# Overlap of the first attention phase's prologue with the tokenizer loop on VectorE, ScalarE and TensorE, and the place of attention B's output projection in the TensorE order

A Trainium2 kernel in raw Bass, reviewed for correctness before it was run.

## The reference

~~~python
import numpy as np
import jax
import jax.numpy as jnp
def _softmax(x, axis=-1):
    return jax.nn.softmax(x, axis=axis)
def _gelu(x):
    return jax.nn.gelu(x, approximate=True)
def _silu(x):
    return jax.nn.silu(x)
def _sigmoid(x):
    return jax.nn.sigmoid(x)
def _layernorm(x, axis=-1, eps=1e-05):
    m = jnp.mean(x, axis=axis, keepdims=True)
    v = jnp.var(x, axis=axis, keepdims=True)
    return (x - m) / jnp.sqrt(v + eps)
def _scatter_add(tgt, idx, src, axis=0):
    return tgt.at[idx].add(src)
def _segment_sum(src, seg, n):
    return jax.ops.segment_sum(src, seg, n)
kernel_name = 'mk_vit_tower_d2_tok_img768_r4_a18938'
def setup_inputs(seed: int=0):
    np.random.seed(seed)
    _w = jnp.asarray
    def _rec_inputs():
        import jax
        import jax.numpy as jnp
        _rk = jax.random.key(seed)
        x = 7.57192e-06 + 1.00007 * jax.random.normal(jax.random.fold_in(_rk, 1), (64, 96, 96, 3), jnp.float32)
        return x
    x = _rec_inputs()
    def _L0_tok_setup():
        import jax, jax.numpy as jnp
        import numpy as np
        PATCH = 16
        DIM = 192
        EPS = 0.001
        def _shifts(x):
            zw = jnp.zeros_like(x[:, :, :1, :])
            right = jnp.concatenate([zw, x[:, :, :-1, :]], axis=2)
            left = jnp.concatenate([x[:, :, 1:, :], zw], axis=2)
            zh = jnp.zeros_like(x[:, :1, :, :])
            down = jnp.concatenate([zh, x[:, :-1, :, :]], axis=1)
            up = jnp.concatenate([x[:, 1:, :, :], zh], axis=1)
            return [right, left, down, up]
        def _patchify(x, p):
            b, H, W, C = x.shape
            hh, ww = (H // p, W // p)
            x = x.reshape(b, hh, p, ww, p, C)
            x = x.transpose(0, 1, 3, 2, 4, 5)
            return x.reshape(b, hh * ww, p * p * C)
        key = jax.random.key(seed)
        k1, k2 = jax.random.split(key)
        b, H, Wd, C = (64, 224, 224, 3)
        F = PATCH * PATCH * 5 * C
        x = jax.random.normal(k1, (b, H, Wd, C), dtype=jnp.float32)
        gamma = jnp.ones((F,), dtype=jnp.float32)
        beta = jnp.zeros((F,), dtype=jnp.float32)
        W = jax.random.normal(k2, (F, DIM), dtype=jnp.float32)
        bb = jnp.zeros((DIM,), dtype=jnp.float32)
        return {'x': x, 'gamma': gamma, 'beta': beta, 'W': W, 'b': bb}
    _L0_tok_all = _L0_tok_setup()
    _L0_tok_in = {k: v for k, v in _L0_tok_all.items() if k in ('gamma', 'beta', 'W', 'b')}
    del _L0_tok_all
    def _L0_attn_setup():
        import jax, jax.numpy as jnp
        import numpy as np
        FEATS = 192
        HEAD = 12
        HD = FEATS // HEAD
        B, N = (128, 197)
        key = jax.random.key(seed)
        k0, k1, k2 = jax.random.split(key, 3)
        x = jax.random.normal(k0, (B, N, FEATS), dtype=jnp.float32)
        W_qkv = jax.random.normal(k1, (HEAD, HD, 3 * HD), dtype=jnp.float32) * 0.05
        b_qkv = jnp.zeros((HEAD, 3 * HD), dtype=jnp.float32)
        W_out = jax.random.normal(k2, (FEATS, FEATS), dtype=jnp.float32) * 0.02
        b_out = jnp.zeros((FEATS,), dtype=jnp.float32)
        return {'x': x, 'W_qkv': W_qkv, 'b_qkv': b_qkv, 'W_out': W_out, 'b_out': b_out}
    _L0_attn_all = _L0_attn_setup()
    _L0_attn_in = {k: v for k, v in _L0_attn_all.items() if k in ('W_qkv', 'b_qkv', 'W_out', 'b_out')}
    del _L0_attn_all
    def _L0_ffn_setup():
        import jax, jax.numpy as jnp
        import numpy as np
        DIM = 192
        H = 12
        HD = 64
        SHARED = 2
        ROUTED = 2
        E_ROUTED = H - SHARED
        LN_EPS = 1e-05
        def _layernorm(x, w, b):
            m = x.mean(-1, keepdims=True)
            v = ((x - m) ** 2).mean(-1, keepdims=True)
            return (x - m) * jax.lax.rsqrt(v + LN_EPS) * w + b
        key = jax.random.key(seed)
        ks = jax.random.split(key, 12)
        B, N = (4, 512)
        s = 0.02
        return {'x': jax.random.normal(ks[0], (B, N, DIM), jnp.float32), 'qkv_w': jax.random.normal(ks[1], (DIM, 3 * H * HD), jnp.float32) * s, 'qkv_b': jnp.zeros((3 * H * HD,), jnp.float32), 'q_norm_w': jnp.ones((HD,), jnp.float32), 'q_norm_b': jnp.zeros((HD,), jnp.float32), 'k_norm_w': jnp.ones((HD,), jnp.float32), 'k_norm_b': jnp.zeros((HD,), jnp.float32), 'wg_w': jax.random.normal(ks[2], (DIM, E_ROUTED), jnp.float32) * s, 'wg0_w': jax.random.normal(ks[3], (DIM, 2), jnp.float32) * s, 'wg1_w': jax.random.normal(ks[4], (DIM, SHARED), jnp.float32) * s, 'proj_w': jax.random.normal(ks[5], (H * HD, DIM), jnp.float32) * s, 'proj_b': jnp.zeros((DIM,), jnp.float32)}
    _L0_ffn_all = _L0_ffn_setup()
    _L0_ffn_in = {k: v for k, v in _L0_ffn_all.items() if k in ('qkv_w', 'qkv_b', 'q_norm_w', 'q_norm_b', 'k_norm_w', 'k_norm_b', 'wg_w', 'wg0_w', 'wg1_w', 'proj_w', 'proj_b')}
    del _L0_ffn_all
    def _L1_attn_setup():
        import jax, jax.numpy as jnp
        import numpy as np
        DIM = 192
        HEADS = 12
        DIM_HEAD = 64
        INNER = HEADS * DIM_HEAD
        L = 64
        EPS = 1e-08
        key = jax.random.key(seed)
        k1, k2, k3, k4 = jax.random.split(key, 4)
        x = jax.random.normal(k1, (2, 1024, DIM), dtype=jnp.float32)
        w_qkv = jax.random.normal(k2, (3 * INNER, DIM), dtype=jnp.float32) * DIM ** (-0.5)
        w_out = jax.random.normal(k3, (DIM, INNER), dtype=jnp.float32) * INNER ** (-0.5)
        b_out = jax.random.normal(k4, (DIM,), dtype=jnp.float32) * 0.01
        scale = jnp.full((HEADS,), np.log2(L * L - L), dtype=jnp.float32)
        return {'x': x, 'w_qkv': w_qkv, 'w_out': w_out, 'b_out': b_out, 'scale': scale}
    _L1_attn_all = _L1_attn_setup()
    _L1_attn_in = {k: v for k, v in _L1_attn_all.items() if k in ('w_qkv', 'w_out', 'b_out', 'scale')}
    del _L1_attn_all
    def _L1_ffn_setup():
        import jax, jax.numpy as jnp
        import numpy as np
        N_EMBD = 192
        FULL_SIZE = 16 * N_EMBD
        K = 4 * N_EMBD
        B, T = (8, 256)
        def _topk_mask(ck, k):
            probs = jax.nn.softmax(ck, axis=-1)
            _, idx = jax.lax.top_k(probs, k)
            b = jnp.arange(probs.shape[0])[:, None]
            return jnp.zeros_like(probs).at[b, idx].set(1.0)
        key = jax.random.key(seed)
        k0, k1, k2, k3, k4 = jax.random.split(key, 5)
        s = lambda fan_in: 1.0 / np.sqrt(fan_in)
        return {'x': jax.random.normal(k0, (B, T, N_EMBD), dtype=jnp.float32), 'w1': jax.random.normal(k1, (N_EMBD // 16, N_EMBD), dtype=jnp.float32) * s(N_EMBD), 'w2': jax.random.normal(k2, (FULL_SIZE, N_EMBD // 16), dtype=jnp.float32) * s(N_EMBD // 16), 'w_mfc': jax.random.normal(k3, (FULL_SIZE, N_EMBD), dtype=jnp.float32) * s(N_EMBD), 'w_proj': jax.random.normal(k4, (N_EMBD, FULL_SIZE), dtype=jnp.float32) * s(FULL_SIZE)}
    _L1_ffn_all = _L1_ffn_setup()
    _L1_ffn_in = {k: v for k, v in _L1_ffn_all.items() if k in ('w1', 'w2', 'w_mfc', 'w_proj')}
    del _L1_ffn_all
    return {'x': x, 'L0_tok_gamma': _L0_tok_in['gamma'], 'L0_tok_beta': _L0_tok_in['beta'], 'L0_tok_W': _L0_tok_in['W'], 'L0_tok_b': _L0_tok_in['b'], 'L0_attn_W_qkv': _L0_attn_in['W_qkv'], 'L0_attn_b_qkv': _L0_attn_in['b_qkv'], 'L0_attn_W_out': _L0_attn_in['W_out'], 'L0_attn_b_out': _L0_attn_in['b_out'], 'L0_ffn_qkv_w': _L0_ffn_in['qkv_w'], 'L0_ffn_qkv_b': _L0_ffn_in['qkv_b'], 'L0_ffn_q_norm_w': _L0_ffn_in['q_norm_w'], 'L0_ffn_q_norm_b': _L0_ffn_in['q_norm_b'], 'L0_ffn_k_norm_w': _L0_ffn_in['k_norm_w'], 'L0_ffn_k_norm_b': _L0_ffn_in['k_norm_b'], 'L0_ffn_wg_w': _L0_ffn_in['wg_w'], 'L0_ffn_wg0_w': _L0_ffn_in['wg0_w'], 'L0_ffn_wg1_w': _L0_ffn_in['wg1_w'], 'L0_ffn_proj_w': _L0_ffn_in['proj_w'], 'L0_ffn_proj_b': _L0_ffn_in['proj_b'], 'L1_attn_w_qkv': _L1_attn_in['w_qkv'], 'L1_attn_w_out': _L1_attn_in['w_out'], 'L1_attn_b_out': _L1_attn_in['b_out'], 'L1_attn_scale': _L1_attn_in['scale'], 'L1_ffn_w1': _L1_ffn_in['w1'], 'L1_ffn_w2': _L1_ffn_in['w2'], 'L1_ffn_w_mfc': _L1_ffn_in['w_mfc'], 'L1_ffn_w_proj': _L1_ffn_in['w_proj']}
def reference(x, L0_tok_gamma, L0_tok_beta, L0_tok_W, L0_tok_b, L0_attn_W_qkv, L0_attn_b_qkv, L0_attn_W_out, L0_attn_b_out, L0_ffn_qkv_w, L0_ffn_qkv_b, L0_ffn_q_norm_w, L0_ffn_q_norm_b, L0_ffn_k_norm_w, L0_ffn_k_norm_b, L0_ffn_wg_w, L0_ffn_wg0_w, L0_ffn_wg1_w, L0_ffn_proj_w, L0_ffn_proj_b, L1_attn_w_qkv, L1_attn_w_out, L1_attn_b_out, L1_attn_scale, L1_ffn_w1, L1_ffn_w2, L1_ffn_w_mfc, L1_ffn_w_proj):
    import jax
    import jax.numpy as jnp
    def _L0_tok_ref(x, gamma, beta, W, b):
        import jax, jax.numpy as jnp
        import numpy as np
        PATCH = 16
        DIM = 192
        EPS = 0.001
        def _shifts(x):
            zw = jnp.zeros_like(x[:, :, :1, :])
            right = jnp.concatenate([zw, x[:, :, :-1, :]], axis=2)
            left = jnp.concatenate([x[:, :, 1:, :], zw], axis=2)
            zh = jnp.zeros_like(x[:, :1, :, :])
            down = jnp.concatenate([zh, x[:, :-1, :, :]], axis=1)
            up = jnp.concatenate([x[:, 1:, :, :], zh], axis=1)
            return [right, left, down, up]
        def _patchify(x, p):
            b, H, W, C = x.shape
            hh, ww = (H // p, W // p)
            x = x.reshape(b, hh, p, ww, p, C)
            x = x.transpose(0, 1, 3, 2, 4, 5)
            return x.reshape(b, hh * ww, p * p * C)
        x5 = jnp.concatenate([x] + _shifts(x), axis=-1)
        tokens = _patchify(x5, PATCH)
        mu = jnp.mean(tokens, axis=-1, keepdims=True)
        var = jnp.mean(jnp.square(tokens - mu), axis=-1, keepdims=True)
        ln = (tokens - mu) * jax.lax.rsqrt(var + EPS) * gamma + beta
        return jnp.einsum('bnf,fd->bnd', ln, W) + b
    def _L0_attn_ref(x, W_qkv, b_qkv, W_out, b_out):
        import jax, jax.numpy as jnp
        import numpy as np
        FEATS = 192
        HEAD = 12
        HD = FEATS // HEAD
        B, N = (128, 197)
        b, n, f = x.shape
        h, hd = (W_qkv.shape[0], W_qkv.shape[1])
        xh = x.reshape(b, n, h, hd)
        qkv = jnp.einsum('bnhd,hde->bnhe', xh, W_qkv) + b_qkv
        q, k, v = jnp.split(qkv, 3, axis=-1)
        scale = jnp.asarray(f, x.dtype) ** 0.5
        scores = jnp.einsum('bihd,bjhd->bhij', q, k) / scale
        p = jax.nn.softmax(scores, axis=-1)
        attn = jnp.einsum('bhij,bjhd->bihd', p, v)
        out = attn.reshape(b, n, f) @ W_out + b_out
        return out
    def _L0_ffn_ref(x, qkv_w, qkv_b, q_norm_w, q_norm_b, k_norm_w, k_norm_b, wg_w, wg0_w, wg1_w, proj_w, proj_b):
        import jax, jax.numpy as jnp
        import numpy as np
        DIM = 192
        H = 12
        HD = 64
        SHARED = 2
        ROUTED = 2
        E_ROUTED = H - SHARED
        LN_EPS = 1e-05
        def _layernorm(x, w, b):
            m = x.mean(-1, keepdims=True)
            v = ((x - m) ** 2).mean(-1, keepdims=True)
            return (x - m) * jax.lax.rsqrt(v + LN_EPS) * w + b
        B, N, C = x.shape
        scale = HD ** (-0.5)
        gates = jax.nn.softmax(x @ wg_w, axis=-1)
        _, idx = jax.lax.top_k(gates, ROUTED)
        mask = jax.nn.one_hot(idx, E_ROUTED, dtype=gates.dtype).sum(-2)
        rg = gates * mask
        denom = jnp.clip(rg.sum(-1, keepdims=True), jnp.finfo(rg.dtype).eps, None)
        routed_gates = rg / denom * ROUTED
        qkv = (x @ qkv_w + qkv_b).reshape(B, N, 3, H, HD)
        qkv = jnp.transpose(qkv, (2, 0, 3, 1, 4))
        q, k, v = (qkv[0], qkv[1], qkv[2])
        q = _layernorm(q, q_norm_w, q_norm_b)
        k = _layernorm(k, k_norm_w, k_norm_b)
        attn = jax.nn.softmax(jnp.einsum('bhqd,bhkd->bhqk', q * scale, k), axis=-1)
        o = jnp.einsum('bhqk,bhkd->bhqd', attn, v)
        o = jnp.transpose(o, (0, 2, 1, 3))
        shared_gates = jax.nn.softmax(x @ wg1_w, axis=-1) * SHARED
        w0 = jax.nn.softmax(x @ wg0_w, axis=-1) * 2.0
        shared_gates = w0[..., 0:1] * shared_gates
        routed_gates = w0[..., 1:2] * routed_gates
        masked_gates = jnp.concatenate([shared_gates, routed_gates], axis=-1)
        o = (masked_gates[..., None] * o).reshape(B, N, H * HD)
        return o @ proj_w + proj_b
    def _L1_attn_ref(x, w_qkv, w_out, b_out, scale):
        import jax, jax.numpy as jnp
        import numpy as np
        DIM = 192
        HEADS = 12
        DIM_HEAD = 64
        INNER = HEADS * DIM_HEAD
        L = 64
        EPS = 1e-08
        b, n, d = x.shape
        h, dh = (HEADS, DIM_HEAD)
        qkv = x @ w_qkv.T
        q, k, v = jnp.split(qkv, 3, axis=-1)
        q, k, v = (t.reshape(b, n, h, dh).transpose(0, 2, 1, 3) for t in (q, k, v))
        q = q * jax.lax.rsqrt(jnp.linalg.norm(q, axis=1, keepdims=True) + EPS)
        k = k * jax.lax.rsqrt(jnp.linalg.norm(k, axis=1, keepdims=True) + EPS)
        dots = jnp.einsum('bhid,bhjd->bhij', q, k)
        scores = jax.nn.softmax(dots / scale[:, None, None], axis=-1)
        out = jnp.einsum('bhij,bhjd->bhid', scores, v)
        out = out.transpose(0, 2, 1, 3).reshape(b, n, h * dh)
        return out @ w_out.T + b_out
    def _L1_ffn_ref(x, w1, w2, w_mfc, w_proj):
        import jax, jax.numpy as jnp
        import numpy as np
        N_EMBD = 192
        FULL_SIZE = 16 * N_EMBD
        K = 4 * N_EMBD
        B, T = (8, 256)
        def _topk_mask(ck, k):
            probs = jax.nn.softmax(ck, axis=-1)
            _, idx = jax.lax.top_k(probs, k)
            b = jnp.arange(probs.shape[0])[:, None]
            return jnp.zeros_like(probs).at[b, idx].set(1.0)
        pooled = x.mean(axis=1)
        ck = jax.nn.relu(pooled @ w1.T) @ w2.T
        mask = _topk_mask(ck, K)
        h = jnp.einsum('btd,fd->btf', x, w_mfc) * mask[:, None, :]
        h = jax.nn.relu(h)
        out = jnp.einsum('btf,ef->bte', h, w_proj)
        return out
    h = _L0_tok_ref(x, L0_tok_gamma, L0_tok_beta, L0_tok_W, L0_tok_b)
    h = h + _L0_attn_ref(_layernorm(h, axis=-1), L0_attn_W_qkv, L0_attn_b_qkv, L0_attn_W_out, L0_attn_b_out)
    h = h + _L0_ffn_ref(_layernorm(h, axis=-1), L0_ffn_qkv_w, L0_ffn_qkv_b, L0_ffn_q_norm_w, L0_ffn_q_norm_b, L0_ffn_k_norm_w, L0_ffn_k_norm_b, L0_ffn_wg_w, L0_ffn_wg0_w, L0_ffn_wg1_w, L0_ffn_proj_w, L0_ffn_proj_b)
    h = h + _L1_attn_ref(_layernorm(h, axis=-1), L1_attn_w_qkv, L1_attn_w_out, L1_attn_b_out, L1_attn_scale)
    h = h + _L1_ffn_ref(_layernorm(h, axis=-1), L1_ffn_w1, L1_ffn_w2, L1_ffn_w_mfc, L1_ffn_w_proj)
    return h
_drawn_inputs = setup_inputs
def setup_inputs(seed=0):
    import zlib
    import numpy as np
    out = dict(_drawn_inputs(seed))
    spreads = {'L0_tok_gamma': (1.0, 0.2),
     'L0_tok_beta': (0.0, 0.1),
     'L0_tok_b': (0.0, 0.8),
     'L0_attn_b_qkv': (0.0, 0.8),
     'L0_attn_b_out': (0.0, 0.8),
     'L0_ffn_qkv_b': (0.0, 0.8),
     'L0_ffn_q_norm_w': (1.0, 0.6),
     'L0_ffn_q_norm_b': (0.0, 0.8),
     'L0_ffn_k_norm_w': (1.0, 0.6),
     'L0_ffn_k_norm_b': (0.0, 2.0),
     'L0_ffn_proj_b': (0.0, 0.8),
     'L1_attn_scale': (11.977279663085938, 0.6)}
    factors = {'L0_attn_W_qkv': 8.0,
     'L0_attn_W_out': 8.0,
     'L0_ffn_qkv_w': 8.0,
     'L0_ffn_wg_w': 8.0,
     'L0_ffn_wg0_w': 8.0,
     'L0_ffn_wg1_w': 8.0,
     'L0_ffn_proj_w': 8.0,
     'L1_attn_w_qkv': 8.0,
     'L1_attn_w_out': 8.0,
     'L1_attn_b_out': 24.374,
     'L1_ffn_w1': 8.0,
     'L1_ffn_w2': 8.0,
     'L1_ffn_w_mfc': 8.0,
     'L1_ffn_w_proj': 8.0}
    for name, (base, spread) in spreads.items():
        noise = np.random.default_rng([zlib.crc32(name.encode()), seed]).standard_normal(out[name].shape)
        drawn = base * np.exp(spread * noise) if base else spread * noise
        out[name] = jnp.asarray(drawn.astype(out[name].dtype))
    for name, factor in factors.items():
        out[name] = (out[name] * factor).astype(out[name].dtype)
    return out
~~~

## The kernel before

This version passed the check below.

Parts that the change does not touch are left out, as marked.

~~~python
from contextlib import ExitStack
import numpy as np
import concourse.bass as bass
from concourse import mybir
F32 = mybir.dt.float32
F32R = mybir.dt.float32r
BF16 = mybir.dt.bfloat16
U32 = mybir.dt.uint32
ALU = mybir.AluOpType
ACT = mybir.ActivationFunctionType
AX = mybir.AxisListType
IMAGES, SIDE, CHANNELS, PATCH = 64, 96, 3, 16
DIM, HEADS = 192, 12
PER_SIDE = SIDE // PATCH
TOKENS = PER_SIDE * PER_SIDE
GROUP_IMAGES = 3
GT = GROUP_IMAGES * TOKENS
GROUPS = 22
IMAGES_LAID = GROUPS * GROUP_IMAGES
BATCHES = [2, 4, 4, 4, 4, 4]
WIN = PATCH + 2
SHIFTS = 5
WT = 8
WROWS = 128
FEATS = PATCH * PATCH * CHANNELS * SHIFTS
LO = 64
HID = 3072
HT = HID // 128
TOPK = 768
GATES = 14
MASKED = -1.0e30
# ... lines 32 to 34 left out
def build_in(nc, ins, out, ctx):
    def sem(name):
        return ctx.enter_context(nc.semaphore(name))
# ... lines 38 to 66 left out
    QC = 2304 + GATES
    QD = 2304
# ... lines 69 to 76 left out
    bank = [ctx.enter_context(nc.psum_tensor(f"bank{i}", [128, 512], F32)) for i in range(8)]
# ... lines 78 to 89 left out
    B = Attention("B", shared, weights=wB, wout=oB, bias=None, image_of=image_of, row_of=row_of, loaded=loaded, **common)
    C = Attention("C", shared, weights=splitC, wout=oC, bias=out_bias[:, 0, :], qk_affine=qk_affine, **common)
    F = FeedForward(nc, sem, Plan(region), Plan(shared.end), bank, h, ident, ones, loaded, wD_at)
    D = Attention("D", shared, weights=splitD, wout=oD, bias=out_bias[:, 1, :], head_scale=head_scale, tail=F, **common)
# ... lines 94 to 183 left out
def phase_tokenizer(nc, ctx, sem, early, plan, bank, h, ones, loaded):
# ... lines 185 to 192 left out
    gb = plan("A_gb", [WROWS, SHIFTS * WT, 2])
    seen = plan("A_seen", [WROWS, 2])
    tok_b = plan("A_tok_b", [2, DIM])
    pick = plan("A_pick", [2, 3, 128])
    rows = plan("A_rows", [2, DIM])
    bias = plan("A_bias", [GT, DIM])
    st = [plan(f"A_st{s}", [GT, 5]) for s in range(4)]
    s_w, s_rows, s_rows_sb, s_wide, s_bias, s_sq, s_sum = (sem("A_" + n) for n in (
        "w", "rows", "rows_sb", "wide", "bias", "sq", "sum"))
    s_out, s_mu, s_var, s_log, s_rstd, s_h = (sem("A_" + n) for n in ("out", "mu", "var", "log", "rstd", "h"))
    ld_w = [loaded["tokw0"], loaded["tokw1"], loaded["tokw2"]]
    ld_x = [loaded["tokx0"], loaded["tokx1"], loaded["tokx2"], loaded["tokx2"], loaded["tokx3"], loaded["tokx3"]]
    of_x = [16, 16, 32, 32, 32, 32]
    obank = [bank[2], bank[3], bank[6], bank[7]]
    rbank, wbank = bank[4], bank[5]
    groups = [(u, j) for u, n in enumerate(BATCHES) for j in range(n)]
    CENTRED = SHIFTS * WT + 2
    def weights_here(eng, k):
        eng.wait_ge(ld_w[k // 2], 32 if k < 4 else 16)
    def load(sp, ins, between):
        for dst, name in ((gb[:, :, :], "tok_gb"), (seen[:, :], "tok_seen"), (tok_b[:, :], "tok_b"),
                          (pick[:, :, :], "tok_pick")):
            sp.dma_start(dst, ins[name]).then_inc(loaded["tokc"], 16)
        for k in range(SHIFTS):
            sp.dma_start(w5[:, k], ins["tok_w"][:, k]).then_inc(ld_w[k // 2], 16)
        at = 0
        for u, n in enumerate(BATCHES):
            if u == len(BATCHES) - 1:
                between()
            size = WT * n * GT
            sp.dma_start(x[u][:, :, :], ins["x"][:, at:at + size].rearrange("p (t n) -> p t n", t=WT))\
              .then_inc(ld_x[u], 16)
            at += size
    def vector(dve, ahead):
        dve.wait_ge(loaded["tokc"], 64)
        for k in range(SHIFTS):
            weights_here(dve, k)
            for t in range(WT):
                scale = gb[:, k * WT + t, 0:1]
                if k == 0:
                    dve.tensor_scalar(w[:, t, 0:DIM], w5[:, 0, t, :], scale, None, ALU.mult).then_inc(s_w, 1)
                else:
                    dve.wait_ge(s_w, (k - 1) * WT + t + 1)
                    dve.scalar_tensor_tensor(out=w[:, t, 0:DIM], in0=w5[:, k, t, :], scalar=scale,
                                             in1=w[:, t, 0:DIM], op0=ALU.mult, op1=ALU.add).then_inc(s_w, 1)
        dve.tensor_copy(w[:, :, DIM:], seen[:, 1:2].unsqueeze(1).to_broadcast([WROWS, WT, 1])).then_inc(s_w, 1)
        dve.wait_ge(s_rows, 1)
        dve.tensor_copy(rows[:, :], rbank[0:2, 0:DIM]).then_inc(s_rows_sb, 1)
        dve.wait_ge(s_wide, 1)
        dve.wait_ge(s_w, SHIFTS * WT + 1)
        dve.scalar_tensor_tensor(out=w[:, :, 0:DIM], in0=wbank[0:WROWS, 0:DIM].unsqueeze(1).to_broadcast([WROWS, WT, DIM]),
                                 scalar=seen[:, 1:2], in1=w[:, :, 0:DIM], op0=ALU.mult, op1=ALU.add).then_inc(s_w, 1)
        dve.tensor_copy(bias[:, :], wbank[0:GT, 256:256 + DIM]).then_inc(s_bias, 1)
        def sum_squares(n):
            dve.wait_ge(s_sq, n + 1)
            if n >= 4:
                dve.wait_ge(s_out, n - 3)
            dve.tensor_reduce(sums[n % 4][:, :], squares[n % 4][:, :, :], AX.X, ALU.add).then_inc(s_sum, 1)
        def statistics(n):
            t = st[n % 4]
            dve.wait_ge(s_out, n + 1)
            dve.tensor_copy(t[:, 0:2], obank[n % 4][0:GT, DIM:DIM + 2]).then_inc(s_mu, 1)
            dve.wait_ge(s_mu, n + 1)
            dve.scalar_tensor_tensor(out=t[:, 2:3], in0=t[:, 0:1], scalar=t[:, 0:1], in1=t[:, 1:2], op0=ALU.mult,
                                     op1=ALU.subtract).then_inc(s_var, 1)
        def finish(n):
            dve.wait_ge(s_rstd, n + 1)
            dve.scalar_tensor_tensor(out=h[:, n, :], in0=obank[n % 4][0:GT, 0:DIM], scalar=st[n % 4][:, 4:5],
                                     in1=bias[:, :], op0=ALU.mult, op1=ALU.add).then_inc(s_h, 1)
        dve.wait_ge(s_bias, 1)
        sum_squares(0)
        for n in range(GROUPS):
            if n + 1 < GROUPS:
                sum_squares(n + 1)
            statistics(n)
            if n:
                finish(n - 1)
            if n in (9, 10, 11, 13, 14, 16, 20):
                next(ahead, None)
        finish(GROUPS - 1)
    def scalar(act, ahead):
        def square(n):
            u, j = groups[n]
            if j == 0:
                act.wait_ge(ld_x[u], of_x[u])
            if n >= 4:
                act.wait_ge(s_sum, n - 3)
            act.activation(squares[n % 4][:, :, :].rearrange("p n t -> p t n"), x[u][:, :, j * GT:(j + 1) * GT],
                           ACT.Square).then_inc(s_sq, 1)
        def root(n):
            t = st[n % 4]
            act.wait_ge(s_var, n + 1)
            act.activation(t[:, 3:4], t[:, 2:3], ACT.Ln, bias=1e-3, scale=-1.0).then_inc(s_log, 1)
            act.wait_ge(s_log, n + 1)
            act.activation(t[:, 4:5], t[:, 3:4], ACT.Exp, scale=-0.5).then_inc(s_rstd, 1)
        square(0)
        square(1)
        for n in range(GROUPS):
            root(n)
            if n + 2 < GROUPS:
                square(n + 2)
            if n in (10, 11, 13, 14, 19, 20):
                next(ahead, None)
    def tensor(pe, ahead):
        pe.wait_ge(loaded["tokc"], 64)
        for k in range(SHIFTS):
            weights_here(pe, k)
            for t in range(WT):
                pe.matmul(rbank[0:2, 0:DIM], gb[:, k * WT + t, :], w5[:, k, t, :], start=(k + t == 0), stop=False)
        pe.matmul(rbank[0:2, 0:DIM], pick[:, 0, 0:2], tok_b[:, :], start=False, stop=True).then_inc(s_rows, 1)
        pe.wait_ge(s_rows_sb, 1)
        pe.matmul(wbank[0:128, 0:DIM], pick[:, 1, :], rows[:, :], start=True, stop=True)
        pe.matmul(wbank[0:GT, 256:256 + DIM], pick[:, 2, 0:GT], rows[:, :], start=True, stop=True).then_inc(s_wide, 1)
        def project(n):
            u, j = groups[n]
            if j == 0:
                pe.wait_ge(ld_x[u], of_x[u])
            if n >= 4:
                pe.wait_ge(s_h, n - 3)
            for t in range(WT):
                pe.matmul(obank[n % 4][0:GT, 0:DIM + 1], x[u][:, t, j * GT:(j + 1) * GT], w[:, t, :], start=(t == 0),
                          stop=(t == WT - 1), skip_group_check=True)
        def second_moment(n):
            pe.wait_ge(s_sum, n + 1)
            pe.matmul(obank[n % 4][0:GT, DIM + 1:DIM + 2], sums[n % 4][:, :], seen[:, 0:1], start=True, stop=True,
                      skip_group_check=True).then_inc(s_out, 1)
        pe.wait_ge(s_w, CENTRED)
        project(0)
        for n in range(GROUPS):
            if n + 1 < GROUPS:
                project(n + 1)
            second_moment(n)
            if n in (18, 19, 20):
                next(ahead, None)
    def finished(eng, n=GROUPS):
        eng.wait_ge(s_h, n)
    p.load, p.vector, p.scalar, p.tensor, p.finished = load, vector, scalar, tensor, finished
    return p
def weight_prep(nc, sem, plan, loaded, splitC, splitD):
    class W:
        pass
    p = W()
    QC = splitC[0].shape[1]
    QD = splitD[0].shape[1]
    raw0 = plan("W_raw0", [128, QC])
    raw1 = plan("W_raw1", [128, QC])
    rawb = plan("W_rawb", [97, QC])
    mean = plan("W_mean", [128, 3, 24])
    s_mean, s_centred, s_hi, s_lo, s_zero = (sem("W_" + n) for n in ("mean", "centred", "hi", "lo", "zero"))
    def load(sp, ins):
        sp.wait_ge(s_zero, 1)
        sp.dma_start(raw0[:, :], ins["wC"][0:128, :]).then_inc(loaded["rawC"], 16)
        sp.dma_start(raw1[0:LO, :], ins["wC"][128:192, :]).then_inc(loaded["rawC"], 16)
        sp.dma_start(raw1[LO:128, :], ins["wC"][128:192, :]).then_inc(loaded["rawC"], 16)
        sp.dma_start(rawb[64:65, :], ins["wC"][192:193, :]).then_inc(loaded["rawC"], 16)
        sp.dma_start(rawb[96:97, :], ins["wC"][192:193, :]).then_inc(loaded["rawC"], 16)
        sp.wait_ge(s_lo, 3)
        sp.dma_start(raw0[:, 0:QD], ins["wD"][0:128, :]).then_inc(loaded["rawD"], 16)
        sp.dma_start(raw1[0:LO, 0:QD], ins["wD"][128:192, :]).then_inc(loaded["rawD"], 16)
        sp.dma_start(raw1[LO:128, 0:QD], ins["wD"][128:192, :]).then_inc(loaded["rawD"], 16)
    centred = [(raw0, 0, 128), (raw1, 0, 128), (rawb, 64, 97)]
    def vector(dve, g):
        n = g // 2 - 1
        if not 0 <= n < 3:
            return
        t, lo, hi = centred[n]
        v = t[lo:hi, 0:1536].rearrange("p (a d) -> p a d", d=64)
        if g % 2 == 0:
            dve.wait_ge(loaded["rawC"], 80)
            dve.tensor_reduce(mean[lo:hi, n, :], v, AX.X, ALU.add).then_inc(s_mean, 1)
        else:
            dve.wait_ge(s_mean, n + 1)
            m = mean[lo:hi, n, :].unsqueeze(2).to_broadcast([hi - lo, 24, 64])
            dve.scalar_tensor_tensor(out=v, in0=m, scalar=-1.0 / 64, in1=v, op0=ALU.mult, op1=ALU.add)\
               .then_inc(s_centred, 1)
    def scalar(act, g):
        if g == 5:
            act.wait_ge(s_centred, 1)
            act.copy(splitC[0][:, :], raw0[:, :]).then_inc(s_hi, 1)
        if g == 7:
            act.wait_ge(s_centred, 2)
            act.copy(splitC[2][:, :], raw1[:, :]).then_inc(s_hi, 1)
        if g == 8:
            act.wait_ge(s_centred, 3)
            act.wait_ge(s_zero, 2)
            act.copy(splitC[3][64:65, :], rawb[64:65, :]).then_inc(s_hi, 1)
        if g == 9:
            act.copy(splitC[3][96:97, :], rawb[96:97, :]).then_inc(s_hi, 1)
        if g == 15:
            act.wait_ge(loaded["rawD"], 48)
            act.copy(splitD[0][:, :], raw0[:, 0:QD]).then_inc(s_hi, 1)
        if g == 16:
            act.copy(splitD[2][:, :], raw1[:, 0:QD]).then_inc(s_hi, 1)
    def gpsimd(pool):
        pool.memset(rawb[64:97, :], 0.0).then_inc(s_zero, 1)
        pool.memset(splitC[3][64:97, :].bitcast(F32), 0.0).then_inc(s_zero, 1)
        pool.wait_ge(s_hi, 1)
        pool.wait_ge(s_zero, 2)
        pool.tensor_tensor(splitC[1][:, :], raw0[:, :], splitC[0][:, :].bitcast(F32), ALU.subtract).then_inc(s_lo, 1)
        pool.wait_ge(s_hi, 2)
        pool.wait_ge(s_lo, 1)
        pool.tensor_tensor(splitC[3][0:LO, :], raw1[0:LO, :], splitC[2][0:LO, :].bitcast(F32),
                           ALU.subtract).then_inc(s_lo, 1)
        pool.wait_ge(s_hi, 4)
        pool.wait_ge(s_lo, 2)
        pool.tensor_tensor(splitC[3][96:97, :], rawb[96:97, :], splitC[3][96:97, :].bitcast(F32),
                           ALU.subtract).then_inc(s_lo, 1)
# ... lines 400 to 453 left out
class Attention:
    gate_parts = 13
    gate_ops = 19
    def __init__(self, kind, buf, weights, wout, bias, nc, sem, bank, h, ident, ones, owner, other,
# ... lines 458 to 473 left out
        for g in range(GROUPS + 1):
            before, more = g > 0, g + 1 < GROUPS
            self.turns += [("x", g + 3, 0)] if g + 3 < self.x_turns else []
            self.turns += [("p", g - 1, 0), ("p", g - 1, 1)] if before else []
            self.turns += [("qk", g + 1, 0)] if more else []
            self.turns += [("p", g - 1, 2)] if before else []
            self.turns += [("qk", g + 1, u) for u in range(1, self.qk_uses)] if more else []
        self.turns += [("x", n, 0) for n in range(GROUPS + 4, self.x_turns)]
# ... lines 482 to 493 left out
    def by_vector(self, turn):
        return turn[0] == "qk" and (self.kind == "D" and turn[2] >= 2 or self.kind == "B" and turn[2] == 0)
    def evacuated(self, eng, what, g, n=0, before=0, and_earlier=False):
        first = self.turned(what, g, n) - before
        if g >= 0 and first > 0:
            late = sum(self.by_vector(t) for t in self.turns[:first])
# ... lines 500 to 509 left out
    def vector(self, dve, beside=None):
# ... lines 511 to 698 left out
        if kind == "B":
            for k in range(2):
                dve.memset(b.xf[k][:, 0:384], 0.0).then_inc(s["init"], 1)
            yield
        for n in range(4):
            if n >= 2:
# ... lines 705 to 707 left out
            norm_stats(n)
            yield
        if kind == "B":
            dve.wait_ge(self.loaded["const"], 80)
# ... lines 712 to 718 left out
            dve.tensor_scalar(self.w[:, :, 0, :], self.w[:, :, 0, :], float(DIM) ** -0.5, None, ALU.mult)\
               .then_inc(s["init"], 1)
            yield
        for n in range(2):
            if kind != "B":
# ... lines 724 to 727 left out
            norm_stats(n + 4)
            yield
            if kind == "B":
                values_in(n)
# ... lines 732 to 866 left out
    def scalar(self, act, beside=None):
# ... lines 868 to 930 left out
        def copy_qk(g, u):
            after(act, s["T"], self.turned("qk", g, u))
            if u == (kind == "B"):
                after(act, s["S"], nth(g - 2, 3, 2))
            src = self.turn_bank("qk", g, u)[:, 0:3 * GT].rearrange("p (a n) -> p a n", a=3)
            is_q = u < self.qk_uses // 2
            if is_q:
                q = b.qT[g % 2][:, :, :].rearrange("p (t j) n -> p t j n", j=self.per_tile)
                for j in range(self.per_tile):
                    lo, hi = self.head_rows(j)
                    if kind == "C":
                        ins = act.activation(q[lo:hi, 3 * u:3 * u + 3, j, :], src[lo:hi, :, :], ACT.Identity,
                                             scale=self.qk_affine[lo:hi, 0:1], bias=self.qk_affine[lo:hi, 1:2])
                    else:
                        ins = act.copy(q[lo:hi, 3 * u:3 * u + 3, j, :], src[lo:hi, :, :])
            elif kind == "C":
                t0 = 3 * (u - 2)
                ins = act.activation(b.kT[g % 2][:, t0:t0 + 3, :], src, ACT.Identity, scale=self.qk_affine[:, 2:3],
                                     bias=self.qk_affine[:, 3:4])
            else:
                ins = act.copy(b.kT[g % 2][:, 0:3, :], src)
            ins.then_inc(s["Tev"], 1)
        def exps(g, c):
            after(act, s["max"], nth(g, 3, c))
            if c == 0:
                after(act, s["T"], self.turned("p", g - 2, 2))
            for n in range(4):
                m = 4 * c + n
                act.activation(b.p[g % 2][:, m, :], self.sbank[(3 * g + c) % 2][0:GT, n * GT:(n + 1) * GT], ACT.Exp,
                               bias=b.nmax[:, m:m + 1], accum_out=b.rsum[:, m:m + 1]).then_inc(s["exp"], 1)
        def copy_p(g, c):
            after(act, s["T"], self.turned("p", g, c))
            if c == 0:
                after(act, s["PV"], nth(g - 1, len(self.pv_split), len(self.pv_split) - 1))
            src = self.turn_bank("p", g, c)[0:GT, 0:4 * GT]
            act.copy(b.pT[:, 4 * c:4 * c + 4, :], src.rearrange("p (a n) -> p a n", a=4)).then_inc(s["Tev"], 1)
        def copy_o(g, n):
            w, t0 = self.pv_split[n], 4 * n
            after(act, s["PV"], nth(g, len(self.pv_split), n))
            if n == 0:
                after(act, s["O"], nth(g - 1, 1, 0))
            act.copy(b.oT[:, t0:t0 + w, :], self.pv[n][:, 0:w * GT].rearrange("p (a n) -> p a n", a=w))\
               .then_inc(s["PVev"], 1)
        def gate_exp(g):
            k = g % 2
            after(act, s["gate_d"], nth(g, self.gate_ops, 3))
            act.activation(b.g[k][:, 0:GATES], b.g[k][:, 0:GATES], ACT.Exp).then_inc(s["gate_a"], 1)
        if kind == "B":
            for n in range(4):
                norm_root(n)
                yield
            act.wait_ge(s["init"], self.inits)
            for n in range(2):
                copy_x(n)
                yield
        else:
            act.wait_ge(s["init"], self.inits)
            for n in range(4):
                norm_root(n)
                if n < 2:
                    copy_x(n)
        for n in range(2):
            if kind != "B":
                for c in range(6):
                    copy_chunk(n, c)
                    if c == 3:
                        roots(n, 0)
                if n == 0:
                    roots(0, 1)
            if kind == "C" and n == 0:
                gate_exp(0)
            if n == 0:
                copy_x(2)
            norm_root(n + 4)
        for u in range(self.qk_act):
            if not self.by_vector(("qk", 0, u)):
                copy_qk(0, u)
        for g in range(GROUPS + 1):
            this, before, more = g < GROUPS, g > 0, g + 1 < GROUPS
            chunks = kind != "B" and g + 2 < GROUPS
            if g + 3 < self.x_turns:
                copy_x(g + 3)
            tail_root(g - 3)
            if chunks:
                copy_chunk(g + 2, 0)
            if before:
                copy_p(g - 1, 0)
            if kind == "C" and more:
                gate_exp(g + 1)
            if before:
                copy_p(g - 1, 1)
            if this:
                exps(g, 0)
            if chunks:
                copy_chunk(g + 2, 1)
            if kind != "B" and more:
                copy_qk(g + 1, 0)
            if before:
                copy_p(g - 1, 2)
            if g + 5 < GROUPS and g:
                norm_root(g + 5)
            if kind != "B" and more:
                roots(g + 1, 1)
            if this:
                exps(g, 1)
            if chunks:
                copy_chunk(g + 2, 2)
            if before and kind != "B":
                copy_o(g - 1, 0)
            if chunks:
                copy_chunk(g + 2, 3)
            if kind != "B" and more:
                copy_qk(g + 1, 1)
            if before and len(self.pv_split) > 1:
                copy_o(g - 1, 1)
            if this:
                exps(g, 2)
            if chunks:
                copy_chunk(g + 2, 4)
            if kind == "C" and more:
                copy_qk(g + 1, 2)
            if chunks:
                copy_chunk(g + 2, 5)
            if kind == "C" and more:
                copy_qk(g + 1, 3)
            if chunks:
                roots(g + 2, 0)
            if before and kind == "B":
                copy_o(g - 1, 0)
            if kind == "B" and more:
                copy_qk(g + 1, 1)
            if beside:
                beside(act, g)
        if self.tail:
            tail_root(GROUPS - 2)
            copy_x(GROUPS + 4)
            copy_x(GROUPS + 5)
            tail_root(GROUPS - 1)
            copy_x(GROUPS + 6)
    def tensor(self, pe):
        s, b, kind = self.s, self.b, self.kind
        I = self.ident
        def turn_x(g):
            k = g % 2
            t = self.turn_bank("x", g)
            lo, hi = 0, self.x_tiles
            if g >= GROUPS:
                lo = hi
            else:
# ... lines 1080 to 1082 left out
            if self.tail and g >= 7:
                hi = 4
                after(pe, self.tail.s["xf"], 2 * (g - 6))
            self.evacuated(pe, "x", g, before=2)
            for n in range(lo, hi):
                mm = pe.transpose(t[:, n * GT:(n + 1) * GT], b.xf[k][:, 128 * n:128 * (n + 1)], I[0:GT, 0:GT])
# ... lines 1089 to 1113 left out
        def turn_qk(g, u):
            k = g % 2
            bank = self.turn_bank("qk", g, u)
            self.evacuated(pe, "qk", g, u, before=2)
            if kind == "B":
                self.evacuated(pe, "x", g)
# ... lines 1120 to 1123 left out
                if kind == "B":
                    mm = pe.matmul(o, self.w[:, n, u, :], b.xt[g % 3][:, n, :], start=True, stop=True)
                else:
                    mm = pe.transpose(o, b.raw[k][:, 128 * (3 * u + n):128 * (3 * u + n + 1)], I[0:GT, 0:GT])
            mm.then_inc(s["T"], 1)
        def scores(g, c):
            o = self.sbank[(3 * g + c) % 2]
            after(pe, s["exp"], nth(g, 12, 4 * c - 1) - 4)
            self.evacuated(pe, "qk", g, self.qk_uses - 1, and_earlier=True)
            masked = kind == "B"
            if not masked:
                pe.matmul(o[0:GT, 0:4 * GT], self.owner[:, :], self.other[:, :], start=True, stop=True,
                          skip_group_check=True)
            for n in range(4):
                hd = 4 * c + n
                mm = pe.matmul(o[0:GT, n * GT:(n + 1) * GT], b.qT[g % 2][:, hd, :], b.kT[g % 2][:, hd // self.per_tile, :],
                               start=masked, stop=True, skip_group_check=True)
            mm.then_inc(s["S"], 1)
        def turn_p(g, c):
            t = self.turn_bank("p", g, c)
            self.evacuated(pe, "p", g, c, before=2)
            after(pe, s["pn"], nth(g, 3, c))
            for n in range(4):
                mm = pe.transpose(t[0:GT, n * GT:(n + 1) * GT], b.p[g % 2][:, 4 * c + n, :], I[0:GT, 0:GT])
            mm.then_inc(s["T"], 1)
        def values(g, n):
            k = g % 2
            per = len(self.pv_split)
            after(pe, s["PVev"], nth(g - 1, per, n))
            if n == 1:
                after(pe, s["h"], nth(g - 1, 1, 0))
            self.evacuated(pe, "p", g, 1 if per == 2 and n == 0 else 2)
            after(pe, s["Qev"], nth(g, self.q_per, self.q_per - 1))
            for t in range(self.pv_split[n]):
                for j in range(self.per_tile):
                    hd = (4 * n + t) * self.per_tile + j
                    lo, hi = self.head_rows(hd)
                    mm = pe.matmul(self.pv[n][lo:hi, t * GT:(t + 1) * GT], b.v[g % 4][:, self.vd * hd:self.vd * (hd + 1)],
                                   b.pT[:, hd, :], start=True, stop=True)
            mm.then_inc(s["PV"], 1)
        def output(g):
            after(pe, s["PVev"], nth(g, len(self.pv_split), len(self.pv_split) - 1))
            after(pe, s["h"], nth(g - 1, 1, 0))
            o = self.pv[1][0:GT, 256:256 + DIM]
            for t in range(self.tiles):
                mm = pe.matmul(o, b.oT[:, t, :], self.wout[:, t, :], start=(t == 0), stop=(t == self.tiles - 1))
            mm.then_inc(s["O"], 1)
        if kind == "B":
            pe.wait_ge(self.loaded["const"], 80)
            pe.wait_ge(self.loaded["small"], 112)
        after(pe, s["init"], self.inits)
        turn_x(0)
        yield
        turn_x(1)
        yield
        for n in range(2):
            for c in range(self.q_per):
                project(n, c)
            if n == 0:
                turn_x(2)
            yield
        for u in range(self.qk_uses):
            turn_qk(0, u)
        for g in range(GROUPS + 1):
            this, before, more, more2 = g < GROUPS, g > 0, g + 1 < GROUPS, g + 2 < GROUPS
            chunks = kind != "B" and more2
            if g + 3 < self.x_turns:
                turn_x(g + 3)
            if more2:
                project(g + 2, 0)
            if before:
                turn_p(g - 1, 0)
            if this:
                scores(g, 0)
            if before:
                turn_p(g - 1, 1)
            if chunks:
                project(g + 2, 1)
            if more:
                turn_qk(g + 1, 0)
            if this:
                scores(g, 1)
            if before:
                turn_p(g - 1, 2)
            if chunks:
                project(g + 2, 2)
            if before and kind != "B":
                values(g - 1, 0)
            if chunks:
                project(g + 2, 3)
            if kind != "B" and more:
                turn_qk(g + 1, 1)
            if this:
                scores(g, 2)
            if before:
                values(g - 1, len(self.pv_split) - 1)
            if kind == "B" and more:
                turn_qk(g + 1, 1)
            if chunks:
                project(g + 2, 4)
            if kind != "B" and more:
                turn_qk(g + 1, 2)
            if chunks:
                project(g + 2, 5)
            if before:
                output(g - 1)
            if kind != "B" and more:
                turn_qk(g + 1, 3)
        for n in range(GROUPS + 4, self.x_turns):
            turn_x(n)
class FeedForward:
    NT = GROUPS * GT
    NI = GROUPS * GROUP_IMAGES
    BITS = 30
    UNIT = 4
    LAG = 3
    UNITS = [4, 4, 4, 4, 3, 3]
    OUT = 2 * DIM
    def __init__(self, nc, sem, plan, late, bank, h, ident, ones, loaded, above):
        self.h, self.ident, self.bank, self.loaded = h, ident, bank, loaded
        two = range(2)
        self.xh = late("f_xh", [128, 2, self.NT], F32R)
        self.xl = late("f_xl", [128, self.NT], F32R)
        self.pooled = late("f_pooled", [128, 2, self.NI])
        self.stats = [late(f"f_stats{s}", [GT, 6]) for s in two]
        self.mv = [late(f"f_mv{s}", [GT, 2]) for s in two]
        self.logv = [late(f"f_logv{s}", [GT, 1]) for s in two]
        self.rstd = [late(f"f_rstd{s}", [GT, 1]) for s in two]
        self.w1 = late("f_w1", [128, 2, 12])
        self.c1 = late("f_c1", [12, self.NI])
        self.half = HID // 2
        self.small = late("f_small", [128, 24])
        self.word = late("f_word", [128, 4], U32)
        self.bits = late("f_bits", [128, self.BITS], U32)
        self.halves = late("f_halves", [128, 3, 128])
        self.w2 = Plan_at(late, late.at)("f_w2", [12, HID])
        assert late.at + 4 * HID <= above, (late.at, above)
        self.wd = late("f_wd", [128, HT, self.OUT], F32R)
        self.maskT = late("f_maskT", [128, HT, self.NI])
        self.p = late("f_p", [128, self.half])
        self.eq = late("f_eq", [128, self.half], BF16)
        self.scan = late("f_scan", [128, self.half])
        self.wu = [plan(f"f_wu{n}", [128, HID], F32R) for n in range(4)]
        at = plan.at
        self.raw = [plan(f"f_raw{n}", [128, HID]) for n in two]
        self.raw_down = Plan_at(plan, at)("f_raw_down", [128, HT, DIM])
        again = Plan_at(plan, at)
        self.hid = [again(f"f_hid{n}", [128, self.UNIT * GT]) for n in range(4)]
        self.hid_hi = [again(f"f_hid_hi{n}", [128, self.UNIT * GT], F32R) for n in range(4)]
        self.hid_lo = [again(f"f_hid_lo{n}", [128, self.UNIT * GT], F32R) for n in range(4)]
        assert again.at <= plan.at
        self.oT = [plan(f"f_oT{n}", [128, self.UNIT * GT]) for n in two]
        names = ("stats mv log rstd xf xh xl pool c1 c1s ck max nmax exp rsum rinv p cand count step "
                 "base eq mask other sum total need padding mT mTev up hid hi lo dn dhi dlo h whi wlo oT back").split()
        self.s = {n: sem("F_" + n) for n in names}
    def load(self, sp, ins):
        sp.dma_start(self.w1[:, 0, :], ins["w1"][0:128, :]).then_inc(self.loaded["ffn"], 16)
        sp.dma_start(self.w1[0:LO, 1, :], ins["w1"][128:192, :]).then_inc(self.loaded["ffn"], 16)
        sp.dma_start(self.w2[:, :], ins["w2"]).then_inc(self.loaded["ffn"], 16)
        sp.dma_start(self.halves[:, :, :], ins["halves"]).then_inc(self.loaded["ffn"], 16)
        sp.dma_start(self.bits[:, :], ins["bits"]).then_inc(self.loaded["ffn"], 16)
    def load_weights(self, sp, ins):
        sp.dma_start(self.raw[0][:, :], ins["w_mfc"][0:128, :]).then_inc(self.loaded["rawU"], 16)
        sp.dma_start(self.raw[1][0:LO, :], ins["w_mfc"][128:192, :]).then_inc(self.loaded["rawU"], 16)
        sp.dma_start(self.raw[1][LO:128, :], ins["w_mfc"][128:192, :]).then_inc(self.loaded["rawU"], 16)
        sp.wait_ge(self.s["wlo"], 2)
        sp.dma_start(self.raw_down[:, :, :], ins["w_proj"]).then_inc(self.loaded["wdn"], 16)
    def cols(self, g):
        return slice(g * GT, (g + 1) * GT)
    def tensor_select(self, pe):
        s, sm = self.s, self.small
        pe.wait_ge(self.loaded["ffn"], 80)
        o = self.bank[6]
        pe.matmul(o[0:12, 0:IMAGES], self.w1[:, 0, :], self.pooled[:, 0, 0:IMAGES], start=True, stop=False)
        pe.matmul(o[0:12, 0:IMAGES], self.w1[0:LO, 1, :], self.pooled[0:LO, 1, 0:IMAGES], start=False, stop=True)\
          .then_inc(s["c1"], 1)
        pe.wait_ge(s["c1s"], 1)
        for c in range(self.half // 512):
            for a in range(2):
                at = self.half * a + 512 * c
                mm = pe.matmul(self.bank[c][64 * a:64 * a + 64, :], self.c1[:, 0:IMAGES], self.w2[:, at:at + 512],
                               start=True, stop=True)
            mm.then_inc(s["ck"], 1)
# ... lines 1307 to 1360 left out
    def vector_select(self, dve):
        s, sm, w = self.s, self.small, self.word
        CK = self.half // 512
# ... lines 1364 to 1420 left out
    def tiles(self):
        g0 = 0
        for u, n in enumerate(self.UNITS):
            for t in range(HT):
                yield u, g0, n, t
            g0 += n
    def columns(self, g0, n):
# ... lines 1428 to 1563 left out
def layouts(x, L0_tok_gamma, L0_tok_beta, L0_tok_W, L0_tok_b, L0_attn_W_qkv, L0_attn_b_qkv, L0_attn_W_out,
# ... lines 1565 to 1569 left out
    A = {}
# ... lines 1571 to 1634 left out
    A["qk_affine"] = np.ascontiguousarray(np.stack([np.tile(np.asarray(v), 2) for v in (
# ... lines 1636 to 1648 left out
    A["bits"] = np.tile(np.array([1 << (FeedForward.BITS - 1 - n) for n in range(FeedForward.BITS)], np.uint32), (128, 1))
# ... lines 1650 to 1655 left out
    A["other"] = full_depth(np.tile(np.repeat((1 - np.eye(GROUP_IMAGES)) * MASKED, TOKENS, 1), (1, 4)).astype(f))
    return A
def kernel(**inputs):
# ... lines 1659 to 1662 left out
    ins = {name: nc.dram_tensor(f"in_{name}", a.shape, mybir.dt.from_np(a.dtype), kind="ExternalInput").ap()
           for name, a in arrays.items()}
    out = nc.dram_tensor("out_tokens", (IMAGES, TOKENS, DIM), F32, kind="ExternalOutput").ap()
# ... lines 1666 to 1669 left out
~~~

## The change

The change pulls more of attention B's prologue under the tokenizer's group loop: the `next(ahead, None)` steps move to earlier groups on all three engines, there are more of them, and `scalar` gains a yield so that `copy_x(2)` and the later `norm_root` calls can be stepped too. In the tokenizer, `finish(n - 1)` goes before `statistics(n)`, so that a finished group's `h` and its PSUM bank are released sooner. For kind B, `output(g - 2)` is issued after `scores(g, 0)` in the next trip, so TensorE does not stall on ScalarE's `copy_o` at the end of each trip.

~~~diff
--- before.py
+++ after.py
@@ -263,12 +263,12 @@
         sum_squares(0)
         for n in range(GROUPS):
             if n + 1 < GROUPS:
                 sum_squares(n + 1)
-            statistics(n)
             if n:
                 finish(n - 1)
-            if n in (9, 10, 11, 13, 14, 16, 20):
+            statistics(n)
+            if n in (4, 5, 6, 8, 9, 10, 15, 17):
                 next(ahead, None)
         finish(GROUPS - 1)
     def scalar(act, ahead):
         def square(n):
@@ -290,9 +290,9 @@
         for n in range(GROUPS):
             root(n)
             if n + 2 < GROUPS:
                 square(n + 2)
-            if n in (10, 11, 13, 14, 19, 20):
+            if n in (6, 7, 9, 10, 13, 14, 17, 18, 20):
                 next(ahead, None)
     def tensor(pe, ahead):
         pe.wait_ge(loaded["tokc"], 64)
         for k in range(SHIFTS):
@@ -321,9 +321,9 @@
         for n in range(GROUPS):
             if n + 1 < GROUPS:
                 project(n + 1)
             second_moment(n)
-            if n in (18, 19, 20):
+            if n in (12, 13, 16, 17, 18):
                 next(ahead, None)
     def finished(eng, n=GROUPS):
         eng.wait_ge(s_h, n)
     p.load, p.vector, p.scalar, p.tensor, p.finished = load, vector, scalar, tensor, finished
@@ -1001,8 +1001,9 @@
                 gate_exp(0)
             if n == 0:
                 copy_x(2)
             norm_root(n + 4)
+            yield
         for u in range(self.qk_act):
             if not self.by_vector(("qk", 0, u)):
                 copy_qk(0, u)
         for g in range(GROUPS + 1):
@@ -1194,8 +1195,10 @@
             if before:
                 turn_p(g - 1, 0)
             if this:
                 scores(g, 0)
+            if kind == "B" and g > 1:
+                output(g - 2)
             if before:
                 turn_p(g - 1, 1)
             if chunks:
                 project(g + 2, 1)
@@ -1224,12 +1227,14 @@
             if kind != "B" and more:
                 turn_qk(g + 1, 2)
             if chunks:
                 project(g + 2, 5)
-            if before:
+            if before and kind != "B":
                 output(g - 1)
             if kind != "B" and more:
                 turn_qk(g + 1, 3)
+        if kind == "B":
+            output(GROUPS - 1)
         for n in range(GROUPS + 4, self.x_turns):
             turn_x(n)
 class FeedForward:
     NT = GROUPS * GT
~~~

## The check

The check is the build for the chip, then a run in the instruction-level simulator with its race detector on. The run must end, and the outputs must be finite and agree with the reference within bounds. The ways it can end:

A. it passes
B. a data race: two accesses to the same memory (SBUF, PSUM or DRAM) that nothing orders, a PSUM bank conflict among them
C. a semaphore race: a wait that different increments can meet, or an increment or clear that is not ordered with a wait and can change what the wait sees
D. deadlock or hang: instructions wait on each other for ever, whether the build finds the cycle, the simulator stops, or the run times out
E. NaN or inf turns up in an output or on the way
F. wrong values: finite, but they differ from the reference by more than the check allows
G. a read of memory that was never written or still holds another tile's data, or an access out of bounds
H. the build refuses the kernel: no space, an operand or instruction that the hardware rules do not allow, or a check of the builder such as low-precision accumulation
I. the chip stops the program with an error

## The review, before the run

**Steps taken from the generators.** Each `next(ahead, None)` emits instructions into an engine's in-order stream up to the next `yield`. The Trainium skill's architecture overview says each engine runs its own instruction stream and meets the others only at semaphores. Anything emitted inside the tokenizer loop therefore stands ahead of the tokenizer's remaining groups.

- VectorE, kind B: the visible yields are 1 (memset), 4 (`norm_stats`), 1 (weight scale) and 2 (`norm_stats(n + 4)`), so 8. The new tuple has 8 entries. It fits.
- ScalarE, kind B: 4 after `norm_root`, 2 after `copy_x`, and 2 from the new `yield`, so 8. The tuple `(6, 7, 9, 10, 13, 14, 17, 18, 20)` has 9 entries. The ninth resumes after the last yield.
- TensorE: after `turn_x(0)`, after `turn_x(1)`, and two in `for n in range(2)`, so 4. The tuple `(12, 13, 16, 17, 18)` has 5 entries. The fifth resumes at `for u in range(self.qk_uses): turn_qk(0, u)`, and no yield follows.

The old tuples took 6 of 6 on ScalarE and 3 of 4 on TensorE, so neither overran.

The driver that builds `ahead` is not shown, so a leading step there must be excluded. Without one, the old positions pair exactly: `norm_stats(0..3)` at VectorE 10, 11, 13, 14 and `norm_root(0..3)` at ScalarE 10, 11, 13, 14. The new ones pair one trip apart: 5, 6, 8, 9 with 6, 7, 9, 10. `turn_x(0)` and `turn_x(1)` at 12 and 13 pair with `copy_x` at 13 and 14. A leading step would spoil this pairing.

**What the fifth TensorE step emits.** At n = 18, after `second_moment(18)`, it emits both `turn_qk(0, u)` and then all 23 trips of B. `project(20)` and `second_moment(19)` to `second_moment(21)` come behind all of that.

- TensorE reaches `scores(0, 0)`, if not stopped earlier. It needs group 0's qk turns evacuated (`and_earlier=True`).
- Turn (0, 1) is ScalarE's `copy_qk(0, 1)`, emitted only in the ninth step at n = 20, behind `root(19)`.
- `root(19)` waits for `s_var` 20, from VectorE's `statistics(19)`.
- `statistics(19)` waits for `s_out` 20, from `second_moment(19)`, which sits behind `scores(0, 0)`.

The cycle closes. ScalarE has one of its own: B's remainder stands before `root(21)`, while VectorE's `finish(21)` waits for `s_rstd` 22 and B's remaining VectorE work comes after it.

**Tokenizer reorder.** `finish(n - 1)` needs `s_rstd` n from `root(n - 1)`, which needs `statistics(n - 1)` from the previous trip. It is safe. `st[n % 4]` and `obank[n % 4]` keep four slots, and `project(n)` still waits for `s_h` n - 3.

**Output move.** For B, trips 2 to 22 give `output(0)` to `output(20)`, and `output(GROUPS - 1)` gives the last: 22 in all. `copy_o(g - 1, 0)` waits for O of g - 2, now issued in the same trip after `scores(g, 0)`, which does not depend on that copy. `output(g - 2)` needs `PVev` from the end of ScalarE's previous trip. The hidden part is VectorE's residual add. If it waits for O of g - 1 before evacuating `qk(g + 1, 0)`, it would form a second cycle.

**Turn counts.** `self.turns` does not list outputs, so the T and Tev counts are unchanged.

**PSUM and SBUF.** The tokenizer keeps banks 2, 3, 6, 7 in its loop. B's prologue already ran beside it, so its banks should be disjoint. The earlier `b.xf` memset (n = 4 instead of 9) could overlay live tokenizer memory, but the plan is hidden.

**The extra yield for C and D.** `scalar` was already a generator, so any driver must drain it.

**Numerics and shapes.** Neither changes.

Least trust: the fifth entry in the TensorE tuple, then the ninth in the ScalarE tuple.

Chances: A 6%, B 3%, C 1%, D 86%, E 0.5%, F 1%, G 1%, H 1%, I 0.5%.

Forecast: D

## The result

The version deadlocked.

~~~text
DeadlockException: Deadlock detected!
simulate(): machine quiescent with 29 timeline(s) still parked — deadlock:
  core 0 I-10320: parked on SemWait { wait: SyncWait { sync_type: semaphore, id: 130, ant_name: Some("A_var"), wait_mode: sem_ge_imm, wait_value: Some(20), wait_reg: None }, receive_overhead_ns: 8 }
  core 0 I-10322: parked on DeviceAcquire { device: Engine { engine: Activation, component: WAIT_STAGE }, role: OTHER, parts: DeviceParts { mask: 65535, mode: 0 } }
  core 0 I-10324: parked on DeviceAcquire { device: Engine { engine: Activation, component: WAIT_STAGE }, role: OTHER, parts: DeviceParts { mask: 65535, mode: 0 } }
  core 0 I-10326: parked on DeviceAcquire { device: Engine { engine: Activation, component: WAIT_STAGE }, role: OTHER, parts: DeviceParts { mask: 65535, mode: 0 } }
  core 0 I-10328: parked on DeviceAcquire { device: Engine { engine: Activation, component: WAIT_STAGE }, role: OTHER, parts: DeviceParts { mask: 65535, mode: 0 } }
  core 0 I-10330: parked on DeviceAcquire { device: Engine { engine: Activation, component: WAIT_STAGE }, role: OTHER, parts: DeviceParts { mask: 65535, mode: 0 } }
  core 0 I-10332: parked on DeviceAcquire { device: Engine { engine: Activation, component: WAIT_STAGE }, role: OTHER, parts: DeviceParts { mask: 65535, mode: 0 } }
  core 0 I-10334: parked on DeviceAcquire { device: Engine { engine: Activation, component: WAIT_STAGE }, role: OTHER, parts: DeviceParts { mask: 65535, mode: 0 } }
  core 0 I-10335: parked on DeviceAcquire { device: Engine { engine: Activation, component: WAIT_STAGE }, role: OTHER, parts: DeviceParts { mask: 65535, mode: 0 } }
  core 0 I-10336: parked on DeviceAcquire { device: Engine { engine: Activation, component: ISSUE_QUEUE }, role: OTHER, parts: DeviceParts { mask: 65535, mode: 0 } }
  core 0 I-15167: parked on SemWait { wait: SyncWait { sync_type: semaphore, id: 128, ant_name: Some("A_out"), wait_mode: sem_ge_imm, wait_value: Some(20), wait_reg: None }, receive_overhead_ns: 7 }
  core 0 I-15169: parked on DeviceAcquire { device: Engine { engine: DVE, component: WAIT_STAGE }, role: OTHER, parts: DeviceParts { mask: 65535, mode: 0 } }
  core 0 I-15171: parked on DeviceAcquire { device: Engine { engine: DVE, component: WAIT_STAGE }, role: OTHER, parts: DeviceParts { mask: 65535, mode: 0 } }
  core 0 I-19779: parked on SemWait { wait: SyncWait { sync_type: semaphore, id: 133, ant_name: Some("A_h"), wait_mode: sem_ge_imm, wait_value: Some(22), wait_reg: None }, receive_overhead_ns: 35 }
[cut]
~~~

## The repair

A later version passed the same check. Against the failing version:

~~~diff
--- before.py
+++ after.py
@@ -261,19 +261,19 @@
                                      in1=bias[:, :], op0=ALU.mult, op1=ALU.add).then_inc(s_h, 1)
         dve.wait_ge(s_bias, 1)
         sum_squares(0)
         for n in range(GROUPS):
             if n + 1 < GROUPS:
                 sum_squares(n + 1)
             if n:
                 finish(n - 1)
             statistics(n)
-            if n in (4, 5, 6, 8, 9, 10, 15, 17):
+            if n in (4, 5, 6, 8, 9, 10, 15, 17, 19):
                 next(ahead, None)
         finish(GROUPS - 1)
     def scalar(act, ahead):
         def square(n):
             u, j = groups[n]
             if j == 0:
                 act.wait_ge(ld_x[u], of_x[u])
             if n >= 4:
                 act.wait_ge(s_sum, n - 3)
@@ -736,18 +736,19 @@
                         normalise(n, m)
             if kind == "C" and n == 0:
                 for part in range(self.gate_parts):
                     gates(0, part)
         if kind == "D":
             scale_k(0, 2)
             scale_k(0, 3)
         if kind == "B":
             spread_q(0)
+        yield
         for g in range(GROUPS):
             def gate_step(part):
                 if kind == "C" and g + 1 < GROUPS:
                     gates(g + 1, part)
             more, more2, more3 = g + 1 < GROUPS, g + 2 < GROUPS, g + 3 < GROUPS
             gate_step(0)
             row_max(g, 0)
             if kind != "B" and more3:
                 split_hi(g + 3)
@@ -1000,18 +1001,19 @@
             if kind == "C" and n == 0:
                 gate_exp(0)
             if n == 0:
                 copy_x(2)
             norm_root(n + 4)
             yield
         for u in range(self.qk_act):
             if not self.by_vector(("qk", 0, u)):
                 copy_qk(0, u)
+        yield
         for g in range(GROUPS + 1):
             this, before, more = g < GROUPS, g > 0, g + 1 < GROUPS
             chunks = kind != "B" and g + 2 < GROUPS
             if g + 3 < self.x_turns:
                 copy_x(g + 3)
             tail_root(g - 3)
             if chunks:
                 copy_chunk(g + 2, 0)
             if before:
@@ -1179,18 +1181,19 @@
         yield
         for n in range(2):
             for c in range(self.q_per):
                 project(n, c)
             if n == 0:
                 turn_x(2)
             yield
         for u in range(self.qk_uses):
             turn_qk(0, u)
+        yield
         for g in range(GROUPS + 1):
             this, before, more, more2 = g < GROUPS, g > 0, g + 1 < GROUPS, g + 2 < GROUPS
             chunks = kind != "B" and more2
             if g + 3 < self.x_turns:
                 turn_x(g + 3)
             if more2:
                 project(g + 2, 0)
             if before:
                 turn_p(g - 1, 0)
~~~

## Which parts matter

Each of these was run through the same check:

- the repair without its part at lines 270 to 270 (from `if n in (4, 5, 6, 8, 9, 10, 15, 17):`) of the failing version: passed the check
- only the part of the repair at lines 270 to 270 (from `if n in (4, 5, 6, 8, 9, 10, 15, 17):`) of the failing version: deadlocked, as before
- only the part of the repair at lines 745 to 745 (from `for g in range(GROUPS):`) of the failing version: deadlocked, as before
- only the part of the repair at lines 1009 to 1009 (from `for g in range(GROUPS + 1):`) of the failing version: deadlocked, as before
- only the part of the repair at lines 1188 to 1188 (from `for g in range(GROUPS + 1):`) of the failing version: deadlocked, as before
- the repair without its part at lines 745 to 745 (from `for g in range(GROUPS):`) of the failing version: deadlocked, as before

## Why

The fault is the fifth entry of the TensorE tuple `if n in (12, 13, 16, 17, 18):`. For kind B, `Attention.tensor` has four yields: one after `turn_x(0)`, one after `turn_x(1)`, and two in `for n in range(2)`. After the fourth yield come `turn_qk(0, u)` and the whole `for g in range(GROUPS + 1):` loop, with no further yield. The fifth `next(ahead, None)` therefore emits all of B's remaining TensorE work.

**Code order**
- TensorE, tokenizer trip 18: `second_moment(18)`, then the rest of B, then `project(20)`, `second_moment(19)` and the remainder.
- ScalarE: the eighth step comes at n = 18, then `root(19)`. The ninth step at n = 20 holds `copy_qk(0, 1)`, followed by B's loop.
- VectorE, trip 19: `sum_squares(20)`, `finish(18)`, `statistics(19)`. Its eight steps end at n = 17, on the eighth yield, so `spread_q(0)` comes only after `finish(GROUPS - 1)`.

**Who waits for whom**
- `second_moment(0)` to `second_moment(18)` raise A_out to 19.
- `statistics(19)` waits for 20. This is the VectorE line `A_out` >= 20.
- `statistics(0)` to `statistics(18)` raise A_var to 19, so `root(19)` waits for 20. This is the ScalarE line `A_var` >= 20.
- TensorE can get no further than `scores(0, 0)`. That call needs group 0's qk turns evacuated, and those evacuations sit on ScalarE behind `root(19)` and on VectorE behind `statistics(19)`.
- `second_moment(19)` is behind that point, so the ring is closed.

`finish` has run up to 18, so A_h stands at 19. The line `A_h` >= 22 matches `finished(eng)`, and it is a bystander.

**A second fault of the same kind** did not get its turn in this run. The ScalarE tuple has nine entries against eight yields (4 + 2 + 2). The ninth step puts B's loop ahead of `root(21)`. `exps(0, 0)` there needs B's row maxima from VectorE. Those come after `finish(21)`, which needs `root(21)`.

**The repair.** The yields before the main loops in `scalar` (line 1009) and `tensor` (line 1188) let the last step emit only the group-0 qk work. The loop then follows the tokenizer. That is a cure: the emission order which closes the ring is gone.

Line 1188 alone still deadlocks, so the ScalarE overrun remains enough to hang. Line 1009 alone still deadlocks, so the TensorE overrun is enough too.

The VectorE pair needs care. Without the new entry 19 at line 270, the repair passes. Without the yield at line 745, but with entry 19 kept, it deadlocks. This fits the count: a ninth step against eight yields would release B's VectorE loop after `statistics(19)`. So line 745 guards line 270. With eight entries the new VectorE yield is never reached inside the tokenizer, and lines 1009 and 1188 alone should suffice (not run). Deleting 18 from the TensorE tuple and 20 from the ScalarE tuple should also do (not run).

The swap of `finish` and `statistics` and the move of `output(g - 2)` stay in the passing version, so neither hangs the kernel without the overruns.

**Not settled.** The TensorE wait is in the cut part of the message. It may stop before `scores(0, 0)`, for instance at `turn_x(3)`, whose waits are partly left out. No run removes only line 1009 or only line 1188 from the full repair.

## On a chip

It would most likely hang on a chip as well (not run there). The Trainium skill's page "TensorE: Matmul & The Clock Gate" says that TensorE pulls only weight loads ahead and that matmuls stay in program order, so `second_moment(19)` cannot pass B's stalled matmuls. "Debugging Trainium Hangs" lists unsatisfiable semaphore waits as a cause of hangs.

## The review in hindsight

The review was right, and the deciding step was to count tuple entries against yields on each engine: 8 against 8 on VectorE, 9 against 8 on ScalarE, 5 against 4 on TensorE. It then followed the surplus TensorE step to its end: "At n = 18, after `second_moment(18)`, it emits both `turn_qk(0, u)` and then all 23 trips of B."

The chain it wrote, `root(19)` on `s_var` 20 and `statistics(19)` on `s_out` 20, is what the tool printed. Its claim that ScalarE has a cycle of its own is borne out by the run in which only line 1188 was repaired and the kernel still deadlocked.

It named only `copy_qk(0, 1)` as the missing evacuation. `spread_q(0)` on VectorE is held back in the same way, because it follows the eighth yield, but this does not change the argument. Its doubt about the residual add and the moved `output` was left open. The passing version keeps that move, which closes the doubt.

## What to carry to other kernels

When a generator's steps are interleaved into another loop, count the `next` calls against the yields on every engine. One call beyond the last yield emits all that is left of the generator at that point, and `next(ahead, None)` gives no warning. When a step is added, check that a yield is there to end it, as lines 270 and 745 show. After curing one engine, check the others, since each of two overruns here was enough to hang the kernel.
